# A change to a kernel

A Trainium2 kernel in raw Bass. Each change is traced through the code before it is run; then its result is given, and at the end why.

## The inputs

From the reference program:

~~~python
kernel_name = 'mk_dlrm_tower_d1_rec_r8_937e51'
~~~

The reference program's inputs, by name, type and shape:

~~~text
r_dense_features: float32 [512, 128]
ids: int32 [512, 26]
tbl_0: float32 [1250, 128]
tbl_1: float32 [1000, 128]
tbl_2: float32 [1250, 128]
tbl_3: float32 [125000, 128]
tbl_4: float32 [12500, 128]
tbl_5: float32 [1250, 128]
tbl_6: float32 [1000, 128]
tbl_7: float32 [1000, 128]
tbl_8: float32 [12500, 128]
tbl_9: float32 [12500, 128]
tbl_10: float32 [1000, 128]
tbl_11: float32 [1250, 128]
tbl_12: float32 [12500, 128]
tbl_13: float32 [1000, 128]
tbl_14: float32 [12500, 128]
tbl_15: float32 [1000, 128]
tbl_16: float32 [1000, 128]
tbl_17: float32 [1250, 128]
tbl_18: float32 [12500, 128]
tbl_19: float32 [12500, 128]
tbl_20: float32 [1250, 128]
tbl_21: float32 [1000, 128]
tbl_22: float32 [1000, 128]
tbl_23: float32 [12500, 128]
tbl_24: float32 [1000, 128]
tbl_25: float32 [1000, 128]
W_top1: float32 [607, 512]
b_top1: float32 [512]
W_top2: float32 [512, 256]
b_top2: float32 [256]
W_top3: float32 [256, 1]
~~~

## The kernel

This version passes the check below.

~~~python
from contextlib import ExitStack
from itertools import combinations
import numpy as np
import concourse.bass as bass
from concourse import mybir
ALU = mybir.AluOpType
ACT = mybir.ActivationFunctionType
F32 = mybir.dt.float32
F32R = mybir.dt.float32r
I32 = mybir.dt.int32
U32 = mybir.dt.uint32
P = 128
BATCH, DIM, TABLES = 512, 128, 26
TILES = BATCH // P
FEATURES = TABLES + 1
H1, H2 = 512, 256
ROWS = [1250, 1000, 1250, 125000, 12500, 1250, 1000, 1000, 12500, 12500, 1000, 1250, 12500,
        1000, 12500, 1000, 1000, 1250, 12500, 12500, 1250, 1000, 1000, 12500, 1000, 1000]
ONEHOT = [1, 6, 7, 10, 13, 15, 16, 21, 22, 24, 25]
GATHERED = [t for t in range(TABLES) if t not in ONEHOT]
NOH, NG = len(ONEHOT), len(GATHERED)
CHUNKS = 8
PADDED_ROWS = P * CHUNKS
PARTS = 2
SLOT_FEATURE = [1 + t for t in ONEHOT] + [1 + t for t in GATHERED] + [0]
DENSE_SLOT = FEATURES - 1
AGAIN = [DENSE_SLOT] + [DENSE_SLOT - 4 + g for g in range(4)]
SLOTS = FEATURES + len(AGAIN)
VECTORS = 12
SINGLES = FEATURES - 2 * VECTORS
SINGLES_AT = 9
QUADS = P // 4
UNITS = [(0, 8), (8, 8), (16, 8), (24, 8)]
BLOCKS = 3
CLASSES = VECTORS // BLOCKS
SCALAR_MOVES = (2, 3)
GROUP = 4
GROUPS = [list(range(g, min(g + GROUP, NG - GROUP) if g < NG - GROUP else NG)) for g in (NG - GROUP, *range(0, NG - GROUP, GROUP))]
RING = 4
GROUP_BEHIND = {1: 1, 3: 1, 5: 1, 7: 1, 8: 1, 9: 1}
EARLY_GROUPS = sum(GROUP_BEHIND.values())
WARM_UP = 7
HALVES = 2
SPREAD_REGION = {"vector": 0, "scalar": 1}
EARLY_REGION = 1
SCALAR_SPREADS = 2
SCALAR_CHUNKS = 1
FILL = 10
REST = 256
RESTING_TILES = 2
LATE_TILE = TILES - 1
FINE = (LATE_TILE,)
BIAS_BY_TENSOR = (LATE_TILE,)
PARTS_OF_H1 = [[(0, 1), (2, 3)]] * (TILES - 1) + [[(0, 1), (2,), (3,)]]
def halves_of(t):
    return 1 if t in FINE else 2
def cast_pieces(i):
    return HALVES if i == 0 else 1
def cast_number(i, piece):
    return sum(cast_pieces(k) for k in range(i)) + piece
def vector_of(slot):
    return SINGLES_AT + slot if slot < SINGLES else (slot - SINGLES) // 2
def plan_pairs():
    rows_of = [[f] + [FEATURES + n for n, g in enumerate(AGAIN) if g == f] for f in range(FEATURES)]
    pair_at = {}
    def place(pair, seen):
        for a, b in (pair, pair[::-1]):
            for r in rows_of[a]:
                cell = (r, vector_of(b))
                if cell in seen:
                    continue
                seen.add(cell)
                if cell not in pair_at or place(pair_at[cell][0], seen):
                    pair_at[cell] = (pair, b)
                    return True
        return False
    for pair in combinations(range(FEATURES), 2):
        assert place(pair, set())
    return pair_at
PAIR_AT = plan_pairs()
def plan_steps():
    groups = [("group", t, g) for t in range(TILES) for g in range(len(GROUPS))]
    def take(n):
        out = groups[:n]
        del groups[:n]
        return out
    steps = [("bcast", 0), ("bcast", 1), ("fill",), ("cast", 0, 0), ("mark", 0, 0), ("low", 0, 0), ("cast", 0, 1), ("mark", 0, 1), ("low", 0, 1)]
    steps += [("cast", 1, 0), ("mark", 1, 0), ("low", 1, 0), ("mark", 1, 1)]
    for i in range(NOH):
        n = i + 2
        if n < NOH:
            steps.append(("cast", n, 0))
        steps.append(("onehot", i))
        if i % 2 or i == NOH - 1:
            steps.append(("pair", i // 2))
        if i == NOH - 1:
            steps.append(("pair_rest", i // 2))
        if n < NOH:
            steps += [("bcast", n), ("mark", n, 0), ("low", n, 0), ("mark", n, 1)]
        if i == 0:
            steps.append(("dense",))
        steps += take(GROUP_BEHIND.get(i, 0))
    def gram(t, u):
        return [("gram", t, u)]
    def grams(t):
        return [("gram", t, u) for u in range(len(UNITS))]
    def moves(t, parts=range(4)):
        return [("moves", t, j) for j in parts]
    def layer1(t):
        return [step for part in range(len(PARTS_OF_H1[t])) for step in (("head", t, part), ("layer1", t, part))]
    def heads(t):
        return [("head", t, part) for part in range(len(PARTS_OF_H1[t]))]
    def products(t):
        return [("layer1", t, part) for part in range(len(PARTS_OF_H1[t]))]
    steps += gram(0, 0) + take(1) + gram(0, 1) + take(1) + gram(0, 2) + gram(0, 3) + [("sum",)] + moves(0)
    steps += grams(1) + moves(1) + layer1(0) + take(4) + [("layer2", 0)] + grams(2)
    steps += moves(2) + layer1(1) + take(1) + [("layer2", 1)] + take(1) + layer1(2) + [("layer2", 2)] + take(1)
    steps += [("bias", 3)] + heads(3) + take(1)
    steps += [("group_rest", *steps[-1][1:])] + grams(3) + moves(3)
    return steps + products(3) + [("layer2", 3), ("turn",)]
STEPS = plan_steps()
USES = [s for s in STEPS if s[0] in ("onehot", "group", "layer1", "layer2", "turn")]
USE = {s: n for n, s in enumerate(USES)}
LAST_PAIR = ("pair", (NOH - 1) // 2)
LAST_GROUP = ("group", LATE_TILE, len(GROUPS) - 1)
def evicted_by(s):
    if s[0] == "pair_rest":
        return ("vector",)
    if s[0] in ("dense", "pair", "group_rest", "turn"):
        return ("scalar",)
    if s[0] == "group":
        return ("vector",) if s[1] > 1 and s[2] in (0, 2) else ("scalar",)
    if s[0] == "layer1":
        return ("vector",) if s[2] == 1 else ("scalar",)
    return ("vector",) if s[0] == "layer2" else ()
EVICTIONS = {engine: [s for s in STEPS if engine in evicted_by(s)] for engine in ("scalar", "vector")}
def evictions_until(engine, s):
    return EVICTIONS[engine].index(s) + 1
def early_group(s):
    return s[0] == "group" and s[1] * len(GROUPS) + s[2] < EARLY_GROUPS
def late_group(s):
    return s[0] == "group" and s[1] == LATE_TILE and s[2] >= len(GROUPS) - 2
def first_touches():
    touched = [("layer1" if s[0] == "head" else "layer2", *s[1:]) if s[0] in ("head", "bias") else s for s in STEPS]
    return list(dict.fromkeys(s for s in touched if s in USE))
def plan_banks():
    bank_of, ring = {}, 0
    for s in first_touches():
        if early_group(s) or late_group(s):
            bank_of[s] = ("gram", (s[1] * len(GROUPS) + s[2]) % 2)
        else:
            bank_of[s] = ("ring", ring % RING)
            ring += 1
    emptied_by, holder = {}, {}
    for s in first_touches():
        if late_group(s):
            continue
        if bank_of[s] in holder:
            before = holder[bank_of[s]]
            if before[0] == "onehot":
                before = ("pair", before[1] // 2)
            if before in (LAST_PAIR, LAST_GROUP):
                before = (f"{before[0]}_rest", *before[1:])
            emptied_by[s] = before
        holder[bank_of[s]] = s
    return bank_of, emptied_by
BANK_OF, FREED_WITH = plan_banks()
def build(nc, dense_t, dense_qj_t, masks, ids_cols, ids_rows, tables, w_pairs, w_dense_a, w_dense_b, b1, w2, b2, w3, out):
    ctx = ExitStack()
    with ctx:
        def sb(name, shape, dt=F32):
            return ctx.enter_context(nc.sbuf_tensor(name, shape, dt))
        def sem(name):
            return ctx.enter_context(nc.semaphore(name))
        idx = sb("idx", [P, TILES * TABLES], I32)
        ids_in = sb("ids_in", [NOH, BATCH], I32)
        ids_r = sb("ids_r", [NOH, BATCH], F32R)
        pick = sb("pick", [NOH, NOH], F32R)
        row = sb("row", [P, CHUNKS])
        minus_row = sb("minus_row", [P, CHUNKS])
        ident = sb("ident", [P, P])
        warm = sb("warm", [P, 2])
        rest = sb("rest", [P, REST])
        gath = sb("gath", [P, LATE_TILE, NG, DIM])
        xT = sb("xT", [P, TILES, QUADS, 4, SLOTS])
        table = sb("table", [P, 3, CHUNKS * DIM])
        parts = sb("parts", [P, 2, PARTS, CHUNKS * DIM], F32R)
        distance = sb("distance", [P, 2, BATCH])
        ids_bc = sb("ids_bc", [P, 2, BATCH], I32)
        onehot = sb("onehot", [P, 2, CHUNKS, BATCH], F32R)
        overlaid = sb("overlaid", [P, VECTORS + SINGLES], I32)
        stage = sb("stage", [P, 2, 2, VECTORS, QUADS])
        pairs = sb("pairs", [P, 2, BLOCKS, P])
        wp = sb("wp", [P, BLOCKS, H1])
        wd = sb("wd", [P, 3, H1])
        denseT = sb("denseT", [P, BATCH])
        dense_qj = sb("dense_qj", [P, BATCH])
        b1_sb = sb("b1_sb", [P, H1 // P])
        w2_sb = sb("w2_sb", [P, H1 // P, H2])
        b2_bc = sb("b2_bc", [P, H2])
        ones = sb("ones", [1, P])
        w3_bc = sb("w3_bc", [P, H2])
        h1T = sb("h1T", [P, 2, H1 // P, P])
        h2 = sb("h2", [P, H2])
        h2w = sb("h2w", [P, H2])
        y = sb("y", [P, TILES])
        y_rows = sb("y_rows", [TILES, P])
        bank = [ctx.enter_context(nc.psum_tensor(f"bank{i}", [P, 2, 512], F32)) for i in range(RING // 2)]
        gram = [ctx.enter_context(nc.psum_tensor(f"gram{i}", [P, 2, 512], F32)) for i in range(len(UNITS) // 2)]
        idx_loaded = sem("idx_loaded")
        ids_loaded = sem("ids_loaded")
        ids_rounded = sem("ids_rounded")
        pick_ready = sem("pick_ready")
        bcast_full = {"scalar": sem("bcast_full_for_scalar"), "vector": sem("bcast_full_for_vector")}
        ids_bc_loaded = [sem(f"ids_bc_loaded{i}") for i in range(NOH)]
        table_loaded = [sem(f"table_loaded{i}") for i in range(NOH)]
        denseT_loaded = sem("denseT_loaded")
        dense_qj_loaded = sem("dense_qj_loaded")
        warm_zeroed = sem("warm_zeroed")
        wd_loaded = sem("wd_loaded")
        wp_loaded = sem("wp_loaded")
        b1_loaded = sem("b1_loaded")
        w2_loaded = sem("w2_loaded")
        b2_loaded = sem("b2_loaded")
        w3_loaded = sem("w3_loaded")
        rows_in = [[sem(f"rows_in{p}_{g}") for g in range(len(GROUPS))] for p in range(TILES)]
        rested = sem("rested")
        ident_zeroed = sem("ident_zeroed")
        ident_ready = sem("ident_ready")
        row_ready = sem("row_ready")
        minus_row_ready = sem("minus_row_ready")
        odd_overlaid = sem("odd_overlaid")
        wd_summed = sem("wd_summed")
        distance_ready = sem("distance_ready")
        onehots_ready = {"scalar": sem("onehots_by_scalar"), "vector": sem("onehots_by_vector")}
        high_ready = sem("high_ready")
        parts_ready = sem("parts_ready")
        bank_full = sem("bank_full")
        freed = {"scalar": sem("freed_by_scalar"), "vector": sem("freed_by_vector")}
        gram_full = sem("gram_full")
        base_copied = sem("base_copied")
        masks_loaded = sem("masks_loaded")
        staged = sem("staged")
        moved = {"scalar": sem("moved_by_scalar"), "vector": sem("moved_by_vector")}
        ones_ready = sem("ones_ready")
        biased = sem("biased")
        y_turned = sem("y_turned")
        y_stored = sem("y_stored")
        block = ctx.enter_context(nc.Block())
        def gathered(t, s):
            if t < LATE_TILE:
                return gath[:, t, s, :]
            return table[:, s // CHUNKS, s % CHUNKS * DIM:(s % CHUNKS + 1) * DIM]
        def bank_at(s):
            where, n = BANK_OF[s]
            if where == "ring":
                return bank[n // 2][:, n % 2, :]
            return gram[EARLY_REGION][:, n, :]
        @block.sync
        def _(sp):
            sp.dma_start(idx[:], ids_cols).then_inc(idx_loaded, 16)
            def load_table(i):
                if i >= 3:
                    sp.wait_ge(parts_ready, cast_number(i - 2, 0))
                sp.dma_start(table[:, i % 3, :], tables[ONEHOT[i]].rearrange("(p c) d -> p (c d)", c=CHUNKS)
                             ).then_inc(table_loaded[i], 16)
            def spread_ids(i):
                if i >= SCALAR_SPREADS + 2:
                    sp.wait_ge(onehots_ready["scalar"], HALVES * SCALAR_CHUNKS * (i - 1))
                sp.dma_start(ids_bc[:, i % 2, :], ids_rows[i:i + 1, :].broadcast_to([P, BATCH])
                             ).then_inc(ids_bc_loaded[i], 16)
            load_table(0)
            load_table(1)
            spread_ids(2)
            load_table(2)
            sp.dma_start(dense_qj[:], dense_qj_t).then_inc(dense_qj_loaded, 16)
            for i in range(3, NOH):
                load_table(i)
                spread_ids(i)
            sp.dma_start(denseT[:], dense_t).then_inc(denseT_loaded, 16)
            sp.dma_start(wd[:, 0, :], w_dense_a).then_inc(wd_loaded, 16)
            sp.dma_start(wd[:, 1, :], w_dense_b).then_inc(wd_loaded, 16)
            sp.dma_start(overlaid[:], masks).then_inc(masks_loaded, 16)
            sp.dma_start(wp[:], w_pairs).then_inc(wp_loaded, 16)
            sp.dma_start(b1_sb[:], b1).then_inc(b1_loaded, 16)
            sp.dma_start(w2_sb[:], w2).then_inc(w2_loaded, 16)
            sp.dma_start(b2_bc[:], b2.broadcast_to([P, H2])).then_inc(b2_loaded, 16)
            sp.dma_start(w3_bc[:], w3.broadcast_to([P, H2])).then_inc(w3_loaded, 16)
            sp.wait_ge(y_turned, 1)
            sp.dma_start(out.rearrange("(t p) o -> t (p o)", t=TILES), y_rows[:]).then_inc(y_stored, 16)
            sp.wait_ge(y_stored, 16)
        @block.gpsimd
        def _(pool):
            nc.gpsimd.memset(ident[:], 0.0).then_inc(ident_zeroed, 1)
            pool.wait_ge(ident_zeroed, 1)
            nc.gpsimd.affine_select(out=ident[:], in_=ident[:], compare_op=ALU.not_equal, fill=1.0, base=0,
                                    pattern=[[-1, P]], channel_multiplier=1).then_inc(ident_ready, 1)
            nc.gpsimd.iota(row[:], [[1, CHUNKS]], base=0, channel_multiplier=CHUNKS,
                           allow_small_or_imprecise_dtypes=True).then_inc(row_ready, 1)
            nc.gpsimd.iota(minus_row[:], [[-1, CHUNKS]], base=0, channel_multiplier=-CHUNKS,
                           allow_small_or_imprecise_dtypes=True).then_inc(minus_row_ready, 1)
            pool.wait_ge(idx_loaded, 16)
            for t in range(TILES):
                if t == LATE_TILE:
                    pool.wait_ge(parts_ready, cast_number(NOH, 0))
                for g, group in enumerate(GROUPS):
                    for s in group:
                        nc.gpsimd.indirect_dma_start(
                            gathered(t, s), None, tables[GATHERED[s]],
                            bass.IndirectOffsetOnAxis(
                                idx[:, t * TABLES + GATHERED[s]:t * TABLES + GATHERED[s] + 1].bitcast(U32), 0),
                        ).then_inc(rows_in[t][g], 16)
                    if t < RESTING_TILES:
                        nc.gpsimd.memset(rest[:], 0.0).then_inc(rested, 1)
                        pool.wait_ge(rested, len(GROUPS) * t + g + 1)
        def unit_columns(s, slots, vectors):
            _, t, u = s
            first_quad, quads = UNITS[u]
            n = halves_of(t)
            return (stage[:, t % 2, 0:n, vectors, first_quad:first_quad + quads],
                    gram[u // 2][:, u % 2, 0:quads * n * FEATURES].rearrange("p (q j c) -> p j c q", j=n, c=FEATURES
                                                                             )[:, :, slots, :])
        def overlay_mask(columns, halves, quads):
            n = columns.stop - columns.start
            return overlaid[:, columns].unsqueeze(1).unsqueeze(3).broadcast_to([P, halves, n, quads])
        def bcast_bank(i, engine):
            return gram[SPREAD_REGION[engine]][:, i % 2, :]
        def scalar_ids(i):
            return bcast_bank(i, "scalar") if i < SCALAR_SPREADS else ids_bc[:, i % 2, :]
        def half_chunks(half):
            n = CHUNKS // HALVES
            chunks = list(range(half * n, half * n + n))
            return chunks[:n - SCALAR_CHUNKS], chunks[n - SCALAR_CHUNKS:]
        def cast_columns(i, piece):
            n = CHUNKS * DIM // cast_pieces(i)
            return slice(piece * n, piece * n + n)
        def moves(s, classes):
            _, t, j = s
            for k in classes:
                yield (pairs[32 * k:32 * k + 32, t % 2, :, QUADS * j:QUADS * j + QUADS],
                       stage[32 * j:32 * j + 32, t % 2, j % halves_of(t), BLOCKS * k:BLOCKS * k + BLOCKS, :])
        def pair_slots(s, first_tile, tiles):
            first = 2 * s[1]
            both = min(2, NOH - first)
            n = slice(first_tile * P, (first_tile + tiles) * P)
            return (xT[:, first_tile:first_tile + tiles, :, :, first:first + both].rearrange("p t q j s -> p (t q j) s"),
                    bank[s[1] % (RING // 2)][:, 0:both, n].rearrange("p s n -> p n s"))
        def group_slots(s, first_quad, quads):
            _, t, g = s
            n = len(GROUPS[g])
            firsts = [NOH + GROUPS[g][0]]
            if firsts[0] in AGAIN:
                firsts.append(FEATURES + AGAIN.index(firsts[0]))
            for s0 in firsts:
                yield (xT[:, t, first_quad:first_quad + quads, :, s0:s0 + n].rearrange("p q j s -> p (q j) s"),
                       bank_at(s)[:, 0:n * P].rearrange("p (s n) -> p n s", s=n)[:, 4 * first_quad:4 * (first_quad + quads), :])
        def hidden(s):
            _, t, part = s
            for n, c in enumerate(PARTS_OF_H1[t][part]):
                yield h1T[:, t % 2, c, :], bank_at(s)[:, n * P:(n + 1) * P], b1_sb[:, c:c + 1]
        @block.scalar
        def _(act):
            act.dma_start(ids_in[:], ids_rows).then_inc(ids_loaded, 16)
            act.wait_ge(warm_zeroed, 1)
            nc.scalar.activation(warm[:, 1:2], warm[:, 0:1], ACT.Abs)
            act.wait_ge(minus_row_ready, 1)
            for s in STEPS:
                if s in USE and "scalar" in evicted_by(s):
                    act.wait_ge(bank_full, USE[s] + 1)
                if s[0] == "cast":
                    _, i, piece = s
                    act.wait_ge(table_loaded[i], 16)
                    if i >= 2:
                        act.wait_ge(bank_full, USE[("onehot", i - 2)] + 1)
                    c = cast_columns(i, piece)
                    nc.scalar.copy(parts[:, i % 2, 0, c], table[:, i % 3, c]).then_inc(high_ready, 1)
                elif s[0] == "mark":
                    _, i, half = s
                    if half == 0:
                        if i < SCALAR_SPREADS:
                            act.wait_ge(bcast_full["scalar"], i + 1)
                        else:
                            act.wait_ge(ids_bc_loaded[i], 16)
                    for k, c in enumerate(half_chunks(half)[1]):
                        n = (HALVES * i + half) * SCALAR_CHUNKS + k
                        if n >= 2:
                            act.wait_ge(onehots_ready["scalar"], n - 1)
                        nc.scalar.activation(distance[:, n % 2, :], scalar_ids(i), ACT.Abs,
                                             bias=minus_row[:, c:c + 1]).then_inc(distance_ready, 1)
                        act.wait_ge(distance_ready, n + 1)
                        nc.scalar.activation(onehot[:, i % 2, c, :], distance[:, n % 2, :], ACT.Relu, bias=1.0,
                                             scale=-1.0).then_inc(onehots_ready["scalar"], 1)
                elif s[0] == "gram":
                    n = len(UNITS) * s[1] + s[2]
                    act.wait_ge(gram_full, n + 1)
                    t, u = s[1:]
                    if t >= 2 and u == 0:
                        act.wait_ge(moved["vector"], t - 1)
                    dst, src = unit_columns(s, slice(SINGLES, FEATURES, 2), slice(0, VECTORS))
                    nc.scalar.copy(dst, src).then_inc(base_copied, 1)
                elif s[0] == "moves":
                    _, t, j = s
                    if j == 0:
                        if t >= 2:
                            act.wait_ge(bank_full, USE[("layer1", t - 2, 1)] + 1)
                        act.wait_ge(staged, len(UNITS) * (t + 1))
                    for dst, src in moves(s, SCALAR_MOVES):
                        last = nc.scalar.copy(dst, src)
                    if j == 3:
                        last.then_inc(moved["scalar"], 1)
                elif s[0] == "layer1" and "scalar" in evicted_by(s):
                    if s == ("layer1", 0, 0):
                        act.wait_ge(b1_loaded, 16)
                    if s[1] >= 2:
                        act.wait_ge(bank_full, USE[("layer2", s[1] - 2)] + 1)
                    for dst, src, bias in hidden(s):
                        last = nc.scalar.activation(dst, src, ACT.Relu, bias=bias)
                    last.then_inc(freed["scalar"], 1)
                elif s[0] == "turn":
                    nc.scalar.copy(y_rows[:], bank_at(s)[0:TILES, 0:P]).then_inc(y_turned, 1)
                elif s[0] == "dense":
                    act.wait_ge(dense_qj_loaded, 16)
                    nc.scalar.copy(xT[:, :, :, :, DENSE_SLOT:DENSE_SLOT + 2].rearrange("p t q j s -> p (t q j) s"),
                                   dense_qj[:].unsqueeze(2).broadcast_to([P, BATCH, 2])).then_inc(freed["scalar"], 1)
                elif s[0] == "pair":
                    act.wait_ge(bank_full, USE[("onehot", min(2 * s[1] + 1, NOH - 1))] + 1)
                    dst, src = pair_slots(s, 0, TILES // 2 if s == LAST_PAIR else TILES)
                    nc.scalar.copy(dst, src).then_inc(freed["scalar"], 1)
                elif s[0] == "group" and "scalar" in evicted_by(s):
                    for dst, src in group_slots(s, 0, QUADS // 2 if s == LAST_GROUP else QUADS):
                        last = nc.scalar.copy(dst, src)
                    last.then_inc(freed["scalar"], 1)
                elif s[0] == "group_rest":
                    for dst, src in group_slots(LAST_GROUP, QUADS // 2, QUADS // 2):
                        last = nc.scalar.copy(dst, src)
                    last.then_inc(freed["scalar"], 1)
        @block.vector
        def _(dve):
            nc.vector.memset(warm[:], 0.0).then_inc(warm_zeroed, 1)
            nc.vector.memset(ones[:], 1.0).then_inc(ones_ready, 1)
            dve.wait_ge(ident_ready, 1)
            nc.vector.tensor_copy(pick[:], ident[0:NOH, 0:NOH]).then_inc(pick_ready, 1)
            dve.wait_ge(ids_loaded, 16)
            nc.vector.tensor_copy(ids_r[:], ids_in[:]).then_inc(ids_rounded, 1)
            dve.wait_ge(row_ready, 1)
            for s in STEPS:
                if s in USE and "vector" in evicted_by(s):
                    dve.wait_ge(bank_full, USE[s] + 1)
                if s[0] == "low":
                    _, i, piece = s
                    dve.wait_ge(high_ready, cast_number(i, piece) + 1)
                    c = cast_columns(i, piece)
                    nc.vector.tensor_tensor(parts[:, i % 2, 1, c], table[:, i % 3, c],
                                            parts[:, i % 2, 0, c].bitcast(F32), ALU.subtract).then_inc(parts_ready, 1)
                elif s[0] == "mark":
                    _, i, half = s
                    if half == 0:
                        dve.wait_ge(bcast_full["vector"], i + 1)
                    chunks = half_chunks(half)[0]
                    c = slice(chunks[0], chunks[-1] + 1)
                    nc.vector.tensor_tensor(
                        onehot[:, i % 2, c, :],
                        bcast_bank(i, "vector").unsqueeze(1).broadcast_to([P, len(chunks), BATCH]),
                        row[:, c].unsqueeze(2).broadcast_to([P, len(chunks), BATCH]), ALU.is_equal
                    ).then_inc(onehots_ready["vector"], 1)
                elif s[0] == "gram":
                    n = len(UNITS) * s[1] + s[2]
                    if n == 0:
                        dve.wait_ge(masks_loaded, 16)
                    t, u = s[1:]
                    dve.wait_ge(base_copied, n + 1)
                    quads = UNITS[u][1]
                    dst, src = unit_columns(s, slice(SINGLES + 1, FEATURES, 2), slice(0, VECTORS))
                    nc.vector.copy_predicated(dst, overlay_mask(slice(0, VECTORS), halves_of(t), quads), src).then_inc(odd_overlaid, 1)
                    dve.wait_ge(odd_overlaid, n + 1)
                    dst, src = unit_columns(s, slice(0, SINGLES), slice(SINGLES_AT, SINGLES_AT + SINGLES))
                    nc.vector.copy_predicated(dst, overlay_mask(slice(VECTORS, VECTORS + SINGLES), halves_of(t), quads), src
                                              ).then_inc(staged, 1)
                elif s[0] == "moves":
                    _, t, j = s
                    if j == 0:
                        if t >= 2:
                            dve.wait_ge(bank_full, USE[("layer1", t - 2, 1)] + 1)
                        dve.wait_ge(staged, len(UNITS) * (t + 1))
                    for dst, src in moves(s, [k for k in range(CLASSES) if k not in SCALAR_MOVES]):
                        last = nc.vector.tensor_copy(dst, src)
                    if j == 3:
                        last.then_inc(moved["vector"], 1)
                elif s[0] == "layer1" and "vector" in evicted_by(s):
                    if s == ("layer1", 0, 1):
                        dve.wait_ge(b1_loaded, 16)
                    if s[1] >= 2:
                        dve.wait_ge(bank_full, USE[("layer2", s[1] - 2)] + 1)
                    for dst, src, bias in hidden(s):
                        last = nc.vector.tensor_scalar(dst, src, bias, 0.0, ALU.add, ALU.max)
                    last.then_inc(freed["vector"], 1)
                elif s[0] == "layer2":
                    t = s[1]
                    if t == 0:
                        dve.wait_ge(w3_loaded, 16)
                    else:
                        dve.wait_ge(freed["vector"], evictions_until("vector", ("layer2", t - 1)))
                    before_relu = bank_at(s)[:, 0:H2]
                    if t not in BIAS_BY_TENSOR:
                        if t == 0:
                            dve.wait_ge(b2_loaded, 16)
                        before_relu = h2[:]
                        nc.vector.tensor_tensor(h2[:], bank_at(s)[:, 0:H2], b2_bc[:], ALU.add).then_inc(biased, 1)
                        dve.wait_ge(biased, t + 1)
                    nc.vector.scalar_tensor_tensor(out=h2w[:], in0=before_relu, scalar=0.0, in1=w3_bc[:],
                                                   op0=ALU.max, op1=ALU.mult, accum_out=y[:, t:t + 1]
                                                   ).then_inc(freed["vector"], 1)
                elif s[0] == "pair_rest":
                    dve.wait_ge(freed["scalar"], evictions_until("scalar", LAST_PAIR))
                    dst, src = pair_slots(LAST_PAIR, TILES // 2, TILES // 2)
                    nc.vector.tensor_copy(dst, src).then_inc(freed["vector"], 1)
                elif s[0] == "group" and "vector" in evicted_by(s):
                    for dst, src in group_slots(s, 0, QUADS):
                        last = nc.vector.tensor_copy(dst, src)
                    last.then_inc(freed["vector"], 1)
                elif s[0] == "sum":
                    dve.wait_ge(wd_loaded, 32)
                    nc.vector.tensor_tensor(wd[:, 2, :], wd[:, 0, :], wd[:, 1, :], ALU.add).then_inc(wd_summed, 1)
        @block.tensor
        def _(pe):
            def wait_evicted(engine, s):
                pe.wait_ge(freed[engine], evictions_until(engine, s))
            def wait_slots(t, u):
                groups = [("group", t, g) for g in range(len(GROUPS))]
                for engine, evictions in EVICTIONS.items():
                    last = [s for s in evictions if s[0] in ("dense", "pair") or s in groups or
                            (s[0] == "pair_rest" and t >= TILES // 2) or
                            (s[0] == "group_rest" and t == LATE_TILE and UNITS[u][0] >= QUADS // 2)]
                    if last:
                        wait_evicted(engine, last[-1])
            pe.wait_ge(ident_ready, 1)
            for _ in range(WARM_UP):
                nc.tensor.transpose(bank[0][:, 0, 0:P], ident[:], ident[:])
            for s in STEPS:
                if s in USE:
                    dst = bank_at(s)
                    if s in FREED_WITH and s[0] != "layer1" and s != ("layer2", LATE_TILE):
                        for engine in evicted_by(FREED_WITH[s]):
                            wait_evicted(engine, FREED_WITH[s])
                if s[0] == "bcast":
                    i = s[1]
                    if i == 0:
                        pe.wait_ge(pick_ready, 1)
                        pe.wait_ge(ids_rounded, 1)
                    for engine in ("vector", "scalar") if i < SCALAR_SPREADS else ("vector",):
                        nc.tensor.matmul(bcast_bank(i, engine), pick[:, i:i + 1].broadcast_to([NOH, P]),
                                         ids_r[:], start=True, stop=True).then_inc(bcast_full[engine], 1)
                if s[0] == "fill":
                    for _ in range(FILL):
                        nc.tensor.transpose(bank[0][:, 0, 0:P], ident[:], ident[:])
                if s[0] == "onehot":
                    i = s[1]
                    for c in range(CHUNKS):
                        if c % (CHUNKS // HALVES) == 0:
                            half = HALVES * i + c // (CHUNKS // HALVES)
                            pe.wait_ge(onehots_ready["scalar"], SCALAR_CHUNKS * (half + 1))
                            pe.wait_ge(onehots_ready["vector"], half + 1)
                            piece = c // (CHUNKS // HALVES)
                            if piece < cast_pieces(i):
                                pe.wait_ge(parts_ready, cast_number(i, piece) + 1)
                        for part in range(PARTS):
                            last = nc.tensor.matmul(dst, parts[:, i % 2, part, c * DIM:(c + 1) * DIM],
                                                    onehot[:, i % 2, c, :],
                                                    start=(c == 0 and part == 0),
                                                    stop=(c == CHUNKS - 1 and part == PARTS - 1))
                    last.then_inc(bank_full, 1)
                elif s[0] == "group":
                    _, t, g = s
                    if late_group(s):
                        pe.wait_ge(staged, len(UNITS) * t)
                    pe.wait_ge(rows_in[t][g], 16 * len(GROUPS[g]))
                    for n, slot in enumerate(GROUPS[g]):
                        last = nc.tensor.transpose(dst[:, n * P:(n + 1) * P], gathered(t, slot), ident[:])
                    last.then_inc(bank_full, 1)
                elif s[0] == "gram":
                    _, t, u = s
                    n = len(UNITS) * t + u
                    wait_slots(t, u)
                    first_quad, quads = UNITS[u]
                    if t == 0 and u // 2 == EARLY_REGION:
                        wait_evicted("scalar", [s for s in EVICTIONS["scalar"] if early_group(s)][-1])
                    if t >= 1:
                        pe.wait_ge(staged, n - len(UNITS) + 1)
                    n = halves_of(t)
                    for q in range(quads):
                        for j in range(0, 4, n):
                            items = xT[:, t, first_quad + q, j:j + n, :]
                            last = nc.tensor.matmul(
                                gram[u // 2][32 * j:32 * (j + n), u % 2, q * n * FEATURES:(q + 1) * n * FEATURES],
                                items, items[:, :, 0:FEATURES], start=True, stop=True)
                    last.then_inc(gram_full, 1)
                elif s[0] == "bias":
                    pe.wait_ge(b2_loaded, 16)
                    pe.wait_ge(ones_ready, 1)
                    for engine in evicted_by(FREED_WITH[("layer2", s[1])]):
                        wait_evicted(engine, FREED_WITH[("layer2", s[1])])
                    nc.tensor.matmul(bank_at(("layer2", s[1]))[:, 0:H2], ones[:], b2_bc[0:1, :], start=True, stop=False)
                elif s[0] == "head":
                    _, t, part = s
                    if (t, part) == (0, 0):
                        pe.wait_ge(wd_summed, 1)
                        pe.wait_ge(denseT_loaded, 16)
                    dst = bank_at(("layer1", t, part))
                    for engine in evicted_by(FREED_WITH[("layer1", t, part)]):
                        wait_evicted(engine, FREED_WITH[("layer1", t, part)])
                    for n, c in enumerate(PARTS_OF_H1[t][part]):
                        nc.tensor.matmul(dst[:, n * P:(n + 1) * P], wd[:, 2, c * P:(c + 1) * P],
                                         denseT[:, t * P:(t + 1) * P], start=(n == 0), stop=False,
                                         skip_group_check=True)
                elif s[0] == "layer1":
                    _, t, part = s
                    if t == 0:
                        pe.wait_ge(wp_loaded, 16)
                    for engine in moved:
                        pe.wait_ge(moved[engine], t + 1)
                    for n, c in enumerate(PARTS_OF_H1[t][part]):
                        for r in range(BLOCKS):
                            last = nc.tensor.matmul(dst[:, n * P:(n + 1) * P], wp[:, r, c * P:(c + 1) * P],
                                                    pairs[:, t % 2, r, :], start=False,
                                                    stop=(r == BLOCKS - 1), skip_group_check=True)
                    last.then_inc(bank_full, 1)
                elif s[0] == "layer2":
                    t = s[1]
                    if t == 0:
                        pe.wait_ge(w2_loaded, 16)
                    for part, blocks in enumerate(PARTS_OF_H1[t]):
                        wait_evicted(evicted_by(("layer1", t, part))[0], ("layer1", t, part))
                        for c in blocks:
                            last = nc.tensor.matmul(dst[:, 0:H2], h1T[:, t % 2, c, :], w2_sb[:, c, :],
                                                    start=(c == 0 and t not in BIAS_BY_TENSOR),
                                                    stop=(c == H1 // P - 1))
                    last.then_inc(bank_full, 1)
                elif s[0] == "turn":
                    wait_evicted("vector", ("layer2", TILES - 1))
                    nc.tensor.matmul(dst[0:TILES, 0:P], y[:], ident[:], start=True, stop=True).then_inc(bank_full, 1)
def pair_rows():
    first = np.cumsum([0] + [FEATURES - 1 - f for f in range(FEATURES - 1)])
    rows = np.full((P, BLOCKS), -1)
    for (r, m), (pair, _) in PAIR_AT.items():
        lo, hi = sorted(SLOT_FEATURE[slot] for slot in pair)
        rows[32 * (m // BLOCKS) + r, m % BLOCKS] = DIM + first[lo] + hi - lo - 1
    assert sorted(rows[rows >= 0]) == list(range(DIM, DIM + FEATURES * (FEATURES - 1) // 2))
    return rows
def overlay_masks():
    slots = list(range(SINGLES + 1, FEATURES, 2)) + list(range(SINGLES))
    masks = np.zeros((SLOTS, len(slots)), np.int32)
    for (r, m), (_, column) in PAIR_AT.items():
        if column in slots:
            masks[r, slots.index(column)] = 1
    return np.tile(masks, (4, 1))
def kernel(**inputs):
    import concourse.bacc as bacc
    from concourse.bass_utils import run_bass_kernel_spmd
    w1 = np.asarray(inputs["W_top1"])
    ids = np.asarray(inputs["ids"])
    rows = pair_rows()
    w_pairs = np.zeros((P, BLOCKS, H1), w1.dtype)
    w_pairs[rows >= 0] = w1[rows[rows >= 0]]
    arrays = {
        "dense_t": np.asarray(inputs["r_dense_features"]).T,
        "dense_qj": np.asarray(inputs["r_dense_features"]).reshape(TILES, 4, QUADS, DIM).transpose(3, 0, 2, 1
                                                                                              ).reshape(DIM, BATCH),
        "masks": overlay_masks(),
        "ids_cols": ids.reshape(TILES, 4, QUADS, TABLES).transpose(2, 1, 0, 3).reshape(P, TILES * TABLES),
        "ids_rows": ids.T[ONEHOT].reshape(NOH, TILES, 4, QUADS).transpose(0, 1, 3, 2).reshape(NOH, BATCH),
        **{f"tbl_{t}": np.asarray(inputs[f"tbl_{t}"]) for t in GATHERED},
        **{f"tbl_{t}": np.pad(np.asarray(inputs[f"tbl_{t}"]), ((0, PADDED_ROWS - ROWS[t]), (0, 0))) for t in ONEHOT},
        "w_pairs": w_pairs,
        "w_dense_a": w1[:DIM],
        "w_dense_b": w1[-DIM:],
        "b1": np.asarray(inputs["b_top1"]).reshape(H1 // P, P).T,
        "w2": np.asarray(inputs["W_top2"]).reshape(H1 // P, P, H2).transpose(1, 0, 2),
        "b2": np.asarray(inputs["b_top2"]).reshape(1, H2),
        "w3": np.asarray(inputs["W_top3"]).reshape(1, H2),
    }
    arrays = {f"in_{k}": np.ascontiguousarray(v) for k, v in arrays.items()}
    nc = bacc.Bacc("TRN2", target_bir_lowering=False, num_devices=1)
    aps = {k[3:]: nc.dram_tensor(k, v.shape, mybir.dt.from_np(v.dtype), kind="ExternalInput").ap()
           for k, v in arrays.items()}
    out = nc.dram_tensor("out", (BATCH, 1), F32, kind="ExternalOutput").ap()
    build(nc, aps["dense_t"], aps["dense_qj"], aps["masks"], aps["ids_cols"], aps["ids_rows"], [aps[f"tbl_{t}"] for t in range(TABLES)],
          aps["w_pairs"], aps["w_dense_a"], aps["w_dense_b"], aps["b1"], aps["w2"], aps["b2"], aps["w3"], out)
    return run_bass_kernel_spmd(nc, [arrays], core_ids=[0]).results[0]["out"]
~~~

## The check

Each version is built for the chip and then run in the instruction-level simulator with its race detector on. The run must end, and the outputs must be finite and agree with the reference within bounds. A version can fail by a data race, a semaphore race, a deadlock, NaN or inf, wrong values, a read of memory that it has not written, or a refusal by the build. The simulator fills memory that was never written with NaN and refuses most reads of bytes that still belong to an earlier tile. The race detector takes semaphore waits and drains, with what follows from them, as order. Queue order serves between TensorE's matmuls and transposes, except in the row-tile case below; on another engine it does not order a compute instruction's write after an earlier compute instruction's read, whatever the distance. It also counts as data races, when nothing orders them, two engines on one PSUM bank and 32-partition quadrant, reads included; two matmuls from different row tiles of one tiling mode into one bank and quadrant; and two Pool instructions in which different Q7 cores both read or both write the same 16 partitions, the cores being counted from each operand's start partition. A wait on an engine's compute instruction covers its earlier compute instructions. Most reads of SBUF or PSUM bytes last written under another tensor's name are refused, padding included.

## Change 1, to the kernel above

~~~diff
--- before.py
+++ after.py
@@ -37,7 +37,7 @@
 GROUP = 4
 GROUPS = [list(range(g, min(g + GROUP, NG - GROUP) if g < NG - GROUP else NG)) for g in (NG - GROUP, *range(0, NG - GROUP, GROUP))]
 RING = 4
-GROUP_BEHIND = {1: 1, 3: 1, 5: 1, 7: 1, 8: 1, 9: 1}
+GROUP_BEHIND = {1: 1, 3: 1, 5: 1, 7: 1, 8: 1, 9: 1, NOH - 1: 2}
 EARLY_GROUPS = sum(GROUP_BEHIND.values())
 WARM_UP = 7
 HALVES = 2
@@ -49,11 +49,8 @@
 REST = 256
 RESTING_TILES = 2
 LATE_TILE = TILES - 1
-FINE = (LATE_TILE,)
 BIAS_BY_TENSOR = (LATE_TILE,)
 PARTS_OF_H1 = [[(0, 1), (2, 3)]] * (TILES - 1) + [[(0, 1), (2,), (3,)]]
-def halves_of(t):
-    return 1 if t in FINE else 2
 def cast_pieces(i):
     return HALVES if i == 0 else 1
 def cast_number(i, piece):
@@ -100,8 +97,6 @@
         if i == 0:
             steps.append(("dense",))
         steps += take(GROUP_BEHIND.get(i, 0))
-    def gram(t, u):
-        return [("gram", t, u)]
     def grams(t):
         return [("gram", t, u) for u in range(len(UNITS))]
     def moves(t, parts=range(4)):
@@ -112,11 +107,10 @@
         return [("head", t, part) for part in range(len(PARTS_OF_H1[t]))]
     def products(t):
         return [("layer1", t, part) for part in range(len(PARTS_OF_H1[t]))]
-    steps += gram(0, 0) + take(1) + gram(0, 1) + take(1) + gram(0, 2) + gram(0, 3) + [("sum",)] + moves(0)
-    steps += grams(1) + moves(1) + layer1(0) + take(4) + [("layer2", 0)] + grams(2)
-    steps += moves(2) + layer1(1) + take(1) + [("layer2", 1)] + take(1) + layer1(2) + [("layer2", 2)] + take(1)
-    steps += [("bias", 3)] + heads(3) + take(1)
-    steps += [("group_rest", *steps[-1][1:])] + grams(3) + moves(3)
+    steps += grams(0) + [("sum",)] + moves(0) + grams(1) + take(2) + layer1(0) + take(2) + moves(1)
+    steps += [("layer2", 0)] + grams(2) + moves(2) + layer1(1) + take(1) + [("layer2", 1)] + take(1) + layer1(2)
+    steps += take(1) + [("bias", 3)] + take(1)
+    steps += [("group_rest", *steps[-1][1:])] + grams(3) + moves(3) + [("layer2", 2)] + heads(3)
     return steps + products(3) + [("layer2", 3), ("turn",)]
 STEPS = plan_steps()
 USES = [s for s in STEPS if s[0] in ("onehot", "group", "layer1", "layer2", "turn")]
@@ -316,13 +310,12 @@
         def unit_columns(s, slots, vectors):
             _, t, u = s
             first_quad, quads = UNITS[u]
-            n = halves_of(t)
-            return (stage[:, t % 2, 0:n, vectors, first_quad:first_quad + quads],
-                    gram[u // 2][:, u % 2, 0:quads * n * FEATURES].rearrange("p (q j c) -> p j c q", j=n, c=FEATURES
+            return (stage[:, t % 2, :, vectors, first_quad:first_quad + quads],
+                    gram[u // 2][:, u % 2, 0:quads * 2 * FEATURES].rearrange("p (q j c) -> p j c q", j=2, c=FEATURES
                                                                              )[:, :, slots, :])
-        def overlay_mask(columns, halves, quads):
+        def overlay_mask(columns, quads):
             n = columns.stop - columns.start
-            return overlaid[:, columns].unsqueeze(1).unsqueeze(3).broadcast_to([P, halves, n, quads])
+            return overlaid[:, columns].unsqueeze(1).unsqueeze(3).broadcast_to([P, 2, n, quads])
         def bcast_bank(i, engine):
             return gram[SPREAD_REGION[engine]][:, i % 2, :]
         def scalar_ids(i):
@@ -338,7 +331,7 @@
             _, t, j = s
             for k in classes:
                 yield (pairs[32 * k:32 * k + 32, t % 2, :, QUADS * j:QUADS * j + QUADS],
-                       stage[32 * j:32 * j + 32, t % 2, j % halves_of(t), BLOCKS * k:BLOCKS * k + BLOCKS, :])
+                       stage[32 * j:32 * j + 32, t % 2, j % 2, BLOCKS * k:BLOCKS * k + BLOCKS, :])
         def pair_slots(s, first_tile, tiles):
             first = 2 * s[1]
             both = min(2, NOH - first)
@@ -471,10 +464,10 @@
                     dve.wait_ge(base_copied, n + 1)
                     quads = UNITS[u][1]
                     dst, src = unit_columns(s, slice(SINGLES + 1, FEATURES, 2), slice(0, VECTORS))
-                    nc.vector.copy_predicated(dst, overlay_mask(slice(0, VECTORS), halves_of(t), quads), src).then_inc(odd_overlaid, 1)
+                    nc.vector.copy_predicated(dst, overlay_mask(slice(0, VECTORS), quads), src).then_inc(odd_overlaid, 1)
                     dve.wait_ge(odd_overlaid, n + 1)
                     dst, src = unit_columns(s, slice(0, SINGLES), slice(SINGLES_AT, SINGLES_AT + SINGLES))
-                    nc.vector.copy_predicated(dst, overlay_mask(slice(VECTORS, VECTORS + SINGLES), halves_of(t), quads), src
+                    nc.vector.copy_predicated(dst, overlay_mask(slice(VECTORS, VECTORS + SINGLES), quads), src
                                               ).then_inc(staged, 1)
                 elif s[0] == "moves":
                     _, t, j = s
@@ -586,12 +579,12 @@
                         wait_evicted("scalar", [s for s in EVICTIONS["scalar"] if early_group(s)][-1])
                     if t >= 1:
                         pe.wait_ge(staged, n - len(UNITS) + 1)
-                    n = halves_of(t)
                     for q in range(quads):
-                        for j in range(0, 4, n):
-                            items = xT[:, t, first_quad + q, j:j + n, :]
+                        for half in range(2):
+                            items = xT[:, t, first_quad + q, 2 * half:2 * half + 2, :]
                             last = nc.tensor.matmul(
-                                gram[u // 2][32 * j:32 * (j + n), u % 2, q * n * FEATURES:(q + 1) * n * FEATURES],
+                                gram[u // 2][64 * half:64 * half + 64, u % 2,
+                                             q * 2 * FEATURES:(q + 1) * 2 * FEATURES],
                                 items, items[:, :, 0:FEATURES], start=True, stop=True)
                     last.then_inc(gram_full, 1)
                 elif s[0] == "bias":
~~~

### Trace

1. The hunks, in order.
 - `GROUP_BEHIND` gains `NOH - 1: 2`. `EARLY_GROUPS` goes from 6 to 8, which touches banks `gram[1][:, 0/1, :]`.
 - `FINE` and `halves_of` go, and so does the helper `gram(t, u)` in the planner.
 - The tail of `plan_steps` is reordered: the places of groups, `moves(1)`, `("layer2", 2)`, `("bias", 3)` and `heads(3)`. This changes ring banks, `FREED_WITH`, `USE` and `EVICTIONS`.
 - `unit_columns`, `overlay_mask` and `moves` use 2 halves for every tile. They touch `stage`, `overlaid` and `gram`.
 - The gram matmul uses 64-partition halves for every tile.

2. Count of groups. NG = 15, so `GROUPS` is [11..14], [0..3], [4..7], [8..10], and four tiles give 16 groups. The bodies behind the one-hots take 1+1+1+1+1+1+2 = 8. The tail takes 2+2+1+1+1+1 = 8. All 16 are taken, and the last `take(1)` before `group_rest` yields ("group",3,3), so `steps[-1][1:]` is (3,3). This matches `LAST_GROUP`.

3. Are eight early groups safe in `gram[1]`? Numbers 0..7 are tiles 0 and 1, and `evicted_by` gives scalar for all of them since `s[1] > 1` is false. Number 6 goes to bank 0, whose holder is number 4; number 7 goes to bank 1, with holder number 5. Both take `wait_evicted("scalar", ...)`. The scalar spreads for i = 0, 1 in `gram[1]` are read before onehot 1 passes `onehots_ready["scalar"]` >= 4, and group 0 follows that. gram(0,2) waits for the last early group, now ("group",1,3), whose step precedes it. This closes.

4. Gram with two halves on tile 3. The slice `64 * half:64 * half + 64` holds M = 2*32 = 64 rows, and the columns are 8*2*27 = 432, under 512. The destination `stage[:, 1, :, vectors, 8 quads]` and source `p j c q` agree at [128, 2, 12, 8]. `moves` reads `j % 2`: partitions 32j, half j % 2. In the diagonal block of items 2h and 2h+1, item j sits at partition 32j and column block j % 2. That is the right block. The shapes equal those of tiles 0 to 2.

5. The late groups. ("group",3,2) is number 14, bank 0 of `gram[1]`; (3,3) is number 15, bank 1. Both wait `staged` >= 12, and grams(2) stands earlier in the list. gram(3,2) then waits on vector up to (3,2) and on scalar up to `group_rest`, since `UNITS[2][0]` is 16. gram(3,0) and gram(3,1) read quads 0..15 only and write `gram[0]`. No conflict.

6. Reuse of `stage`. The scalar base copy of gram(2,0) overwrites what scalar's own moves(0) read, and its queue does not order that. The order comes through TensorE: layer1(0) waits `moved["scalar"]` >= 1 before gram(2,0) is issued, and scalar waits `gram_full`. For tile 3, layer1(1) waits `moved` >= 2 before grams(3). Both layer1 steps still stand before those grams.

7. Ring banks by `first_touches`, which counts a head as its layer1 and a bias as its layer2, with index modulo 4:
 - onehot 0..10: indices 0..10, so onehot 10 is in bank 2; `pair_slots` still agrees.
 - (2,0) 11→3; (2,1) 12→0; layer1(0,0) 13→1; layer1(0,1) 14→2; (2,2) 15→3; (2,3) 16→0.
 - layer2(0) 17→1; layer1(1,0) 18→2; layer1(1,1) 19→3; (3,0) 20→0; layer2(1) 21→1; (3,1) 22→2.
 - layer1(2,0) 23→3; layer1(2,1) 24→0; (3,2) late, no ring slot.
 - layer2(3), first touched by ("bias",3): 25→1; (3,3) late, no ring slot.
 - layer2(2) 26→2; layer1(3,0) 27→3; layer1(3,1) 28→0; layer1(3,2) 29→1; turn 30→2.

8. Do the releases up to index 28 precede their users? layer1(0,1) takes bank 2 after `pair_rest`; group (2,2) after (2,0); layer2(0) after layer1(0,0); layer1(1,1) after (2,2); bias(3) after layer2(1); layer2(2) after (3,1); head(3,0) after layer1(2,0); head(3,1) after layer1(2,1). Each holder's product is issued by TensorE earlier in `STEPS`, and its evictor can reach it. All close.

9. Index 29: who holds bank 1 when head(3,2) arrives? The holder is layer2(3), opened by bias(3) at index 25. Between the two stand layer2(2), layer1(3,0) and layer1(3,1), so the distance is 4 = `RING`. In the old order layer2(2) came before the bias, so the three heads sat at distances 1, 2 and 3, and no collision arose.

10. So `FREED_WITH[("layer1", 3, 2)]` is ("layer2", 3). The `"head"` branch runs `for engine in evicted_by(FREED_WITH[("layer1", t, part)]): wait_evicted(engine, ...)`. `evicted_by` gives `("vector",)`, and the wait is `freed["vector"]` >= `evictions_until("vector", ("layer2", 3))`, the last vector eviction of the whole list.

11. Can that count arrive otherwise? VectorE increments it once per eviction. Its layer2(3) step first runs `dve.wait_ge(bank_full, USE[s] + 1)`. `bank_full` reaches that value only after TensorE issues layer1(3,0), (3,1), (3,2) and the layer2(3) matmuls, all behind head(3,2) on TensorE's own queue. TensorE stops at head(3,2), VectorE at the earlier layer1(3,1) eviction, ScalarE at layer1(3,0), and SP at `y_turned`. No instruction outside this ring increments either semaphore. The Trainium skill on debugging hangs names an unsatisfiable set of semaphore waits as a usual cause of a kernel hang.

12. Remaining places. `h1T[:, 0]` rewritten by layer1(2) is behind layer2(0), and `h1T[:, 1]` by layer1(3) behind layer2(1). `pairs[:, 1]` for moves(3) is behind layer1(1,1). `h2w` waits on the previous layer2 eviction. The exclusion of layer1 and of layer2(3) from the generic `FREED_WITH` wait remains covered by the head and bias branches. No race appears before head(3,2).

13. Weighing. The geometry, early groups and buffer reuse hold. Moving `("layer2", 2)` between `("bias", 3)` and `heads(3)` places five ring users where only four banks exist, and the third head waits for a bank whose release depends on it. This holds on every schedule, so the forecast is a deadlock at head(3,2).

Verdict before the run: it deadlocks (chance of passing: 2 in 100).

### Result

The version deadlocked.

~~~text
DeadlockException: Deadlock detected!
simulate(): machine quiescent with 9 timeline(s) still parked — deadlock:
  Core 0: PE waits for DVE, DVE waits for PE.
  Core 0: PE is stuck at I-1553 (Matmult, kernel.py:605): freed_by_vector (Sem167) is 11 and must be >= 13. DVE I-789 (TensorScalarPtr, kernel.py:488) would add 1, but comes 1 instruction after I-788, where DVE is stuck; 1 more instruction would add to it.
  Core 0: DVE is stuck at I-788 (EventSemaphore, just before kernel.py:488): bank_full (Sem165) is 36 and must be >= 38. PE I-1561 (Matmult, kernel.py:616) would add 1, but comes 7 instructions after I-1553, where PE is stuck; 4 more instructions would add to it.
  Core 0: PL is stuck at I-1596 (EventSemaphore, just after kernel.py:302): barrier_Pool_Activation_PE_DVE_SP_gather (Sem96) is 0 and must be >= 4. ACT I-1587 (Drain, just after kernel.py:413) would add 1, but comes 7 instructions after I-569, where ACT is stuck; 3 more instructions would add to it.
  Core 0: SP is stuck at I-99 (DMACopy, kernel.py:284): y_turned (Sem176) is 0 and must be >= 1. ACT I-576 (TensorCopy, kernel.py:413) would add 1, but comes 5 instructions after I-569, where ACT is stuck.
  Core 0: ACT is stuck at I-569 (EventSemaphore, just before kernel.py:410): bank_full (Sem165) is 36 and must be >= 37. PE I-1561 (Matmult, kernel.py:616) would add 1, but comes 7 instructions after I-1553, where PE is stuck; 4 more instructions would add to it.
~~~

## Trying a fix

Steps 9 to 11 found this. PE at line 605 is head(3,2): `freed_by_vector` is 11, through layer2(2), and layer2(3) would make 13. DVE needs `bank_full` 38 for layer1(3,1). The early `("bias", 3)` is the fault; opening it after `("layer2", 2)` frees the third head.

~~~diff
--- before.py
+++ after.py
@@ -110,6 +110,6 @@
     steps += grams(0) + [("sum",)] + moves(0) + grams(1) + take(2) + layer1(0) + take(2) + moves(1)
     steps += [("layer2", 0)] + grams(2) + moves(2) + layer1(1) + take(1) + [("layer2", 1)] + take(1) + layer1(2)
-    steps += take(1) + [("bias", 3)] + take(1)
-    steps += [("group_rest", *steps[-1][1:])] + grams(3) + moves(3) + [("layer2", 2)] + heads(3)
+    steps += take(2)
+    steps += [("group_rest", *steps[-1][1:])] + grams(3) + moves(3) + [("layer2", 2), ("bias", 3)] + heads(3)
     return steps + products(3) + [("layer2", 3), ("turn",)]
 STEPS = plan_steps()
~~~

Layer2(2) now takes ring index 25, bank 1, and layer2(3) takes 26, bank 2, after group (3,1). Head(3,2) at 29 waits only for layer2(2), count 11, whose product precedes it. The turn at 30 waits for layer2(3). `USES` and the eviction lists keep their order, and `steps[-1]` is still group (3,3). The new risk is a fault in the tail that the deadlock hid; the recounted waits show none. Chance of passing: 93 in 100.

The patched version passed the check.

The run confirms that the deadlock is gone and that no second fault shows behind it in the simulator; the patched version was not run on a chip. The patch cures the fault: the waits stay, and head(3,2) now waits for layer2(2), whose product is already issued. It gives up the early place of `("bias", 3)` before the last group and grams(3). The wider early groups and the two-half grams passed only together with the rest.

## Why change 1 failed

The rule is that a queue must not wait on a semaphore count which only its own later work can bring about. It comes from the code: `plan_banks` gives out ring banks by first touch, and a bias counts as its layer2, so the bank is held from the bias until that layer2 is evicted. In the first kernel layer2(2) preceded the bias, so the three heads came 1, 2 and 3 ring users after it and missed its bank. A chip run (not run) would hang too, since the Trainium skill on debugging hangs lists unsatisfiable semaphore waits as a cause.

The trace in hindsight. The forecast was right, and steps 9 to 11 decided it. The message agrees on every stop. Recounting `USES` gives 41 entries, with layer1(3,0) as 37 and layer1(3,1) as 38; the vector list has 13. The failing run got as far as head(3,2) and reported no race. The patched version ran to the end, which supports steps 3 to 6 for the late reuse too, in the simulator only.

To carry over. When a step that opens a bank early (a bias or head) is moved ahead of other ring users, count the ring users first touched before its own eviction. If a later one lands on the same bank and its work must precede that eviction, its wait cannot be met.
